# A change to a kernel

A Trainium2 kernel in Tile for eight cores. Each change is traced through the code before it is run; then its result is given, and at the end why.

## The inputs

From the reference program:

~~~python
kernel_name = 'mk_adj_ffn_d1_adj_r2_b4f3a0'
_drawn_inputs = setup_float32
def setup_float32(seed: int=0):
    np.random.seed(seed)
    _w = jnp.asarray
    def _rec_inputs():
        import jax
        import jax.numpy as jnp
        _gk = jax.random.key(0)
        x = -0.0002928 + 1 * jax.random.normal(jax.random.fold_in(_gk, 1), (3327, 256), jnp.float32)
        _a = jax.random.bernoulli(jax.random.fold_in(_gk, 2), 0.00480914, (3327, 3327))
        _af = _a.astype(jnp.float32)
        adj = _af
        return (x, adj)
    x, adj = _rec_inputs()
    def _L0_gnn_setup():
        import jax, jax.numpy as jnp
        import numpy as np
        N = 4096
        D_IN = 256
        HEADS = 8
        DPH = 256 // HEADS
        EDGE_P = 0.01
        key = jax.random.key(0)
        k1, k2, k3 = jax.random.split(key, 3)
        H = jax.random.normal(k1, (N, D_IN), dtype=jnp.float32)
        adj = (jax.random.uniform(k2, (N, N)) < EDGE_P).astype(jnp.float32)
        limit = float(np.sqrt(6.0 / (D_IN + DPH)))
        W = jax.random.uniform(k3, (HEADS, D_IN, DPH), jnp.float32, -limit, limit)
        b = jnp.zeros((HEADS, DPH), jnp.float32)
        return {'H': H, 'adj': adj, 'W': W, 'b': b}
    _L0_gnn_all = _L0_gnn_setup()
    _L0_gnn_in = {k: v for k, v in _L0_gnn_all.items() if k in ('W', 'b')}
    del _L0_gnn_all
    def _L0_ffn_setup():
        import jax, jax.numpy as jnp
        import numpy as np
        B, S, D, H, E = (4, 512, 256, 1024, 8)
        key = jax.random.key(0)
        ks = jax.random.split(key, 7)
        scale = 1.0 / np.sqrt(D)
        return {'x': jax.random.normal(ks[0], (B, S, D), dtype=jnp.float32), 'Wg': jax.random.normal(ks[1], (D, E), dtype=jnp.float32) * scale, 'bg': jnp.zeros((E,), dtype=jnp.float32), 'W1': jax.random.normal(ks[2], (E, D, H), dtype=jnp.float32) * scale, 'b1': jnp.zeros((E, H), dtype=jnp.float32), 'W2': jax.random.normal(ks[3], (E, H, D), dtype=jnp.float32) * (1.0 / np.sqrt(H)), 'b2': jnp.zeros((E, D), dtype=jnp.float32)}
    _L0_ffn_all = _L0_ffn_setup()
    _L0_ffn_in = {k: v for k, v in _L0_ffn_all.items() if k in ('Wg', 'bg', 'W1', 'b1', 'W2', 'b2')}
    del _L0_ffn_all
    return {'x': x, 'adj': adj, 'L0_gnn_W': _L0_gnn_in['W'], 'L0_gnn_b': _L0_gnn_in['b'], 'L0_ffn_Wg': _L0_ffn_in['Wg'], 'L0_ffn_bg': _L0_ffn_in['bg'], 'L0_ffn_W1': _L0_ffn_in['W1'], 'L0_ffn_b1': _L0_ffn_in['b1'], 'L0_ffn_W2': _L0_ffn_in['W2'], 'L0_ffn_b2': _L0_ffn_in['b2']}
def setup_float32(seed=0):
    import zlib
    import numpy as np
    out = dict(_drawn_inputs(seed))
    spreads = {'L0_gnn_b': (0.0, 0.403),
     'L0_ffn_bg': (0.0, 0.721),
     'L0_ffn_b1': (0.0, 0.8),
     'L0_ffn_b2': (0.0, 0.8)}
    factors = {}
    for name, (base, spread) in spreads.items():
        noise = np.random.default_rng([zlib.crc32(name.encode()), seed]).standard_normal(out[name].shape)
        drawn = base * np.exp(spread * noise) if base else spread * noise
        out[name] = jnp.asarray(drawn.astype(out[name].dtype))
    for name, factor in factors.items():
        out[name] = (out[name] * factor).astype(out[name].dtype)
    return out
def setup_inputs():
    return {k: jnp.asarray(v).astype(jnp.bfloat16) for k, v in setup_float32(0).items()}
~~~

## The kernel

This version passes the check below.

~~~python
import numpy as np
import ml_dtypes
import concourse.bass as bass
import concourse.tile as tile
from concourse import mybir
from concourse.kernels.custom_comms.mesh import tile_mesh_allgather_device
F32, BF16, F16, I32 = mybir.dt.float32, mybir.dt.bfloat16, mybir.dt.float16, mybir.dt.int32
ALU = mybir.AluOpType
ACTF = mybir.ActivationFunctionType
AX = mybir.AxisListType
ET = mybir.EngineType
N, D, E, H = 3327, 256, 8, 1024
TP, NT = 104, 4
R = TP * NT
NC = 26
GROUPS = [(0, 2)] + [(c, c + 4) for c in range(2, 26, 4)]
CAP = 64
NOV = 6
NB = E + NOV
NQ = NB // 2
SLOTS = NB * CAP
FAR = 4096.0
EPS = 1e-5
def row_start(r):
    return r * (N - R) // 7
def input_shard_spec():
    return {}
def _consts():
    c = np.zeros((128, 128 + TP + 128 + 128 + 32), np.float32)
    c[:, :128] = np.eye(128)
    k, m = np.meshgrid(np.arange(TP), np.arange(TP), indexing="ij")
    c[:TP, 128:128 + TP] = (k < m)
    c[:, 128 + TP:256 + TP] = 1.0
    c[:, 256 + TP:384 + TP] = 1.0 / D
    c[:, 384 + TP:] = np.tile(CAP * np.arange(E), NT)
    h = np.zeros((128, SLOTS + TP), np.float16)
    h[:, :SLOTS] = np.arange(SLOTS)
    h[:TP, SLOTS:] = np.eye(TP)
    w8 = np.tile(8.0 - np.arange(E), NT)
    jr = np.repeat(np.arange(NOV), E)
    thr = np.tile(np.arange(1, NOV + 1) * CAP, E)
    ex = np.tile(np.arange(E), NOV)
    k64 = CAP * np.arange(E) - (FAR + CAP * (E - 1))
    f = np.concatenate([w8, jr, thr, ex, np.ones(E), k64])
    f = np.broadcast_to(f, (128, f.size))
    f = np.concatenate([f, np.arange(128)[:, None] + 128 * np.arange(NQ)[None, :]], axis=1)
    return c.astype(ml_dtypes.bfloat16), h, np.ascontiguousarray(f.astype(np.float32))
def kernel(tc, ins, outs):
    nc = tc.nc
    V, S, G, PE = nc.vector, nc.scalar, nc.gpsimd, nc.tensor
    out = outs[0]
    x, adj = ins["x"], ins["adj"]
    cb, ch, cf = _consts()
    cb_d = nc.inline_tensor(cb, name="cb")
    ch_d = nc.inline_tensor(ch, name="ch")
    cf_d = nc.inline_tensor(cf, name="cf")
    pid = nc.sync.partition_id()
    start = nc.sync.snap((pid * (N - R)) // 7, min_val=0, max_val=N - R)
    with (
        tc.sbuf_pool(name="const", bufs=1) as cp,
        tc.sbuf_pool(name="big", bufs=1) as bp,
        tc.sbuf_pool(name="work", bufs=3) as wp,
        tc.psum_pool(name="pp", bufs=1) as pp,
        tc.manual_schedule(),
    ):
        S.preload_act_table_set("natural_log_exp_and_others")
        cbf = cp.tile([128, cb.shape[1]], BF16, name="cbf")
        ident = cbf[:, 0:128]
        tri = cbf[0:TP, 128:128 + TP]
        ones = cbf[:, 128 + TP:256 + TP]
        onesd = cbf[:, 256 + TP:384 + TP]
        e64row = cbf[0:1, 384 + TP:416 + TP]
        xr = bp.tile([128, NC, D], BF16, name="xr")
        at = bp.tile([128, NC, R], BF16, name="at")
        def load_x(g):
            c0, c1 = GROUPS[g]
            lo, hi = c0 * 128, min(c1 * 128, N)
            full = (hi - lo) // 128
            nc.sync.dma_start(xr[:, c0:c0 + full, :],
                              x[lo:lo + full * 128, :].rearrange("(c p) d -> p c d", p=128))
            if lo + full * 128 < hi:
                nc.sync.dma_start(xr[:, c1 - 1, :], x[N - 128:N, :])
        def load_adj(g):
            c0, c1 = GROUPS[g]
            lo, hi = c0 * 128, min(c1 * 128, N)
            if hi - lo < (c1 - c0) * 128:
                nc.sync.dma_start_transpose(at[:, c0:c1 - 1, :], adj[bass.ds(start, R), lo:lo + (c1 - 1 - c0) * 128])
                nc.sync.dma_start_transpose(at[:, c1 - 1:c1, :], adj[bass.ds(start, R), N - 128:N])
            else:
                nc.sync.dma_start_transpose(at[:, c0:c1, :], adj[bass.ds(start, R), lo:hi])
        xl = bp.tile([TP, NT, D], BF16, name="xl")
        gw = cp.tile([128, 2, 8, 32], BF16, name="gw")
        gwf = [gw[:, k, :, :].rearrange("p h e -> p (h e)") for k in range(2)]
        br = cp.tile([82, 128], BF16, name="br")
        wg = cp.tile([128, 2, E], BF16, name="wg")
        gb = cp.tile([1, 2, D], BF16, name="gb")
        bg = cp.tile([TP, E], BF16, name="bg")
        cfs = cp.tile([128, cf.shape[1]], F32, name="cfs")
        chs = cp.tile([128, ch.shape[1]], F16, name="chs")
        G.dma_start(br[0:64, :], ins["L0_ffn_b1"][:, :].rearrange("e (c p) -> (e c) p", p=128))
        G.dma_start(br[64:80, :], ins["L0_ffn_b2"][:, :].rearrange("e (c p) -> (e c) p", p=128))
        G.dma_start(br[80:82, :], ins["L0_gnn_b"][:, :].rearrange("h e -> (h e)").rearrange("(c p) -> c p", p=128))
        G.dma_start(wg[:], ins["L0_ffn_Wg"][:, :].rearrange("(k p) e -> p k e", p=128))
        G.dma_start(gb[:], ins["L0_gnn_b"][:, :].rearrange("h e -> (h e)").unsqueeze(0).unsqueeze(0)
                    .broadcast_to([1, 2, D]))
        G.dma_start(bg[:], ins["L0_ffn_bg"][:].unsqueeze(0).broadcast_to([TP, E]))
        load_x(0)
        load_x(1)
        load_adj(0)
        nc.sync.dma_start(cbf[:], cb_d[:, :])
        for k in range(2):
            nc.sync.dma_start(gw[:, k, :, :],
                              ins["L0_gnn_W"][:, k * 128:(k + 1) * 128, :].rearrange("h p e -> p h e"))
        load_x(2)
        load_adj(1)
        nc.sync.dma_start(xl[:], x[bass.ds(start, R), :].rearrange("(t p) d -> p t d", t=NT))
        load_x(3)
        load_adj(2)
        load_x(4)
        load_adj(3)
        load_x(5)
        load_adj(4)
        load_x(6)
        load_adj(5)
        load_adj(6)
        nc.sync.dma_start(cfs[:], cf_d[:, :])
        nc.sync.dma_start(chs[:], ch_d[:, :])
        iota = chs[:, 0:SLOTS]
        ident16 = chs[0:TP, SLOTS:SLOTS + TP]
        w8v = cfs[0:TP, 0:32].rearrange("p (t e) -> p t e", e=E)
        jrs = cfs[:, 32:80].rearrange("p (j e) -> p j e", e=E)
        thrs = cfs[:, 80:128].rearrange("p (e i) -> p e i", i=NOV)
        exs = cfs[:, 128:176].rearrange("p (j e) -> p j e", e=E)
        on8 = cfs[:, 176:184]
        k64 = cfs[0:TP, 184:192]
        iop = cfs[:, 192:192 + NQ]
        w1 = bp.tile([128, E, 2, H], BF16, name="w1")
        w2 = bp.tile([128, E, 8, D], BF16, name="w2")
        for e in range(E):
            nc.sync.dma_start(w1[:, e, :, :], ins["L0_ffn_W1"][e].rearrange("(k p) h -> p k h", p=128))
            nc.sync.dma_start(w2[:, e, :, :], ins["L0_ffn_W2"][e].rearrange("(c p) d -> p c d", p=128))
        wov1 = bp.tile([128, 4, 2, H], BF16, name="wov1")
        wov2 = bp.tile([128, 4, 8, D], BF16, name="wov2")
        xn = bp.tile([128, NC, D], BF16, name="xn")
        zt = bp.tile([128, 2, R], BF16, name="zt")
        epst = cp.tile([128, 1], F32, name="epst")
        G.memset(epst[:], EPS)
        warm = cp.tile([128, 512], BF16, name="warm")
        V.memset(warm[:], 0.0)
        zrow = warm[0:1, 0:32]
        x2 = [pp.tile([TP, 2, D], F32, name=f"x2{i}") for i in range(2)]
        def misc(shape, dtype, name):
            return pp.tile(shape, dtype, name=name, tag="misc")
        wps = misc([128, 512], F32, "wps")
        for _ in range(15):
            PE.matmul(wps[:], lhsT=warm[:, 0:128], rhs=warm[:], start=True, stop=True)
        def rstd_of(var, n, p, tag):
            r = wp.tile([p, n], F32, name="rstd", tag=tag)
            S.activation(r[:], var, ACTF.Ln, bias=epst[0:p, :])
            S.activation(r[:], r[:], ACTF.Exp, scale=-0.5)
            return r
        NE = "AAGAAVGAAAGAA"
        def stats(g):
            c0, c1 = GROUPS[g]
            n = c1 - c0
            st = wp.tile([128, n, 6], F32, name="st", tag="st")
            mv = wp.tile([128, n, 2], F32, name="mv", tag="mv")
            for i in range(n):
                V.bn_stats(st[:, i, :], xr[:, c0 + i, :])
            for i in range(n):
                V.bn_aggr(mv[:, i, :], st[:, i, :])
            rstd = rstd_of(mv[:, :, 1], n, 128, "rstd")
            nmr = wp.tile([128, n], F32, name="nmr", tag="nmr")
            V.scalar_tensor_tensor(nmr[:], mv[:, :, 0], -1.0, rstd[:], op0=ALU.mult, op1=ALU.mult)
            return mv, rstd, nmr
        def norm(g, sts):
            mv, rstd, nmr = sts
            c0, c1 = GROUPS[g]
            for c in range(c0, c1):
                i = c - c0
                m = NE[c % 13]
                if m == "A":
                    S.activation(xn[:, c, :], xr[:, c, :], ACTF.Identity,
                                 bias=nmr[:, i:i + 1], scale=rstd[:, i:i + 1])
                else:
                    (V if m == "V" else G).tensor_scalar(
                        xn[:, c, :], xr[:, c, :], mv[:, i, 0:1], rstd[:, i:i + 1],
                        op0=ALU.subtract, op1=ALU.mult)
                if c == NC - 1:
                    V.memset(xn[0:1, c, :], 0.0)
        nbc = cp.tile([128, E, 10], F32, name="nbc")
        gbc = cp.tile([128, 2], F32, name="gbc")
        xlt = bp.tile([128, 2, R], BF16, name="xlt")
        wgh = cp.tile([128, 2, 2, E], BF16, name="wgh")
        gh = cp.tile([128, 2, 2, E], BF16, name="gh")
        with (
            tc.psum_pool(name="ptr", bufs=2) as ptr,
            tc.psum_pool(name="pz", bufs=1) as pz,
        ):
            zps = [pz.tile([128, R], F32, name=f"zps{k}") for k in range(2)]
            def mac(c):
                for k in range(2):
                    PE.matmul(zps[k][:], lhsT=xn[:, c, k * 128:(k + 1) * 128], rhs=at[:, c, :],
                              start=(c == 0), stop=(c == NC - 1))
            def split(dst, src):
                V.tensor_copy(dst[:, 0, :, :], src)
                V.tensor_tensor(dst[:, 1, :, :], src, dst[:, 0, :, :], op=ALU.subtract)
            pr = {}
            def prep_a():
                pr["cm"] = misc([128, 128], BF16, "cmpb")
                PE.transpose(pr["cm"][:, 0:82], br[:], ident[0:82, 0:82])
                pr["wtp"] = ptr.tile([128, 2, D], BF16, name="wtp", tag="tr")
                for a in range(2):
                    for k in range(2):
                        PE.transpose(pr["wtp"][:, a, k * 128:(k + 1) * 128], gwf[k][:, a * 128:(a + 1) * 128], ident)
            def prep_b():
                pb = pr["cm"]
                V.tensor_scalar(nbc[:, :, 0:8], pb[:, 0:64].rearrange("p (e c) -> p e c", c=8),
                                -1.0, None, op0=ALU.mult)
                V.tensor_scalar(nbc[:, :, 8:10], pb[:, 64:80].rearrange("p (e c) -> p e c", c=2),
                                -1.0, None, op0=ALU.mult)
                V.tensor_copy(gbc[:], pb[:, 80:82])
                pr["wt"] = cp.tile([128, 2, D], BF16, name="wt")
                S.copy(pr["wt"][:], pr["wtp"][:])
            def prep_c():
                pr["cm"] = misc([128, E], F32, "cm")
                for k in range(2):
                    PE.matmul(pr["cm"][:], lhsT=onesd, rhs=wg[:, k, :], start=(k == 0), stop=(k == 1))
                pr["xl"] = ptr.tile([128, 2, R], BF16, name="xltp", tag="tr")
                for k in range(2):
                    for t in range(NT):
                        PE.transpose(pr["xl"][:, k, t * TP:(t + 1) * TP], xl[:, t, k * 128:(k + 1) * 128],
                                     ident[0:TP, 0:TP])
            def prep_d():
                wgc = cp.tile([128, 2, E], F32, name="wgc")
                V.tensor_tensor(wgc[:], wg[:], pr["cm"][:].unsqueeze(1).broadcast_to([128, 2, E]), op=ALU.subtract)
                split(wgh, wgc[:])
                for k in range(2):
                    S.activation(xlt[:, k, :], pr["xl"][:, k, :], ACTF.Identity, bias=gbc[:, k:k + 1])
            def prep_e():
                gp = misc([128, 2, E], F32, "gp")
                wt = pr["wt"]
                for k in range(2):
                    for a in range(2):
                        for h in range(2):
                            PE.matmul(gp[:, k, :], lhsT=wt[:, a, k * 128:(k + 1) * 128], rhs=wgh[:, h, a, :],
                                      start=(a == 0 and h == 0), stop=(a == 1 and h == 1))
                pr["gp"] = gp
            def prep_f():
                gs = cp.tile([128, 2, E], F32, name="gs")
                V.tensor_copy(gs[:], pr["gp"][:])
                split(gh, gs[:])
            def prep_x2():
                for i in range(2):
                    PE.matmul(x2[i][:].rearrange("p t d -> p (t d)"), lhsT=ones[0:1, 0:TP],
                              rhs=gb[:].rearrange("p t d -> p (t d)"), start=True, stop=False)
                    for u in range(2):
                        PE.matmul(x2[i][:, u, :], lhsT=ident[0:TP, 0:TP], rhs=xl[:, 2 * i + u, :],
                                  start=False, stop=False)
            def prep_lg():
                lg = misc([TP, NT, E], F32, "lg")
                PE.matmul(lg[:].rearrange("p t e -> p (t e)"), lhsT=ones[0:1, 0:TP], rhs=zrow,
                          start=True, stop=False)
                for t in range(NT):
                    for k in range(2):
                        for h in range(2):
                            PE.matmul(lg[:, t, :], lhsT=xlt[:, k, t * TP:(t + 1) * TP], rhs=wgh[:, h, k, :],
                                      start=False, stop=False)
                return lg
            sts = {}
            NG = len(GROUPS)
            for g in range(NG + 1):
                if g < NG:
                    sts[g] = stats(g)
                if g >= 1:
                    norm(g - 1, sts.pop(g - 1))
                if g == 3:
                    prep_b()
                if g == 4:
                    prep_d()
                if g == 5:
                    prep_f()
                if g >= 1:
                    for c in range(*GROUPS[g - 1]):
                        mac(c)
                if g == 2:
                    prep_a()
                if g == 3:
                    prep_c()
                    prep_x2()
                if g == 4:
                    prep_e()
                if g == 5:
                    lg = prep_lg()
            V.tensor_copy(zt[:, 0, :], zps[0][:])
            S.copy(zt[:, 1, :], zps[1][:])
        xn2 = bp.tile([TP, NT, D], BF16, name="xn2")
        P = bp.tile([TP, NT, SLOTS], BF16, name="P")
        PT = bp.tile([128, NQ, R], BF16, name="PT")
        slB = bp.tile([128, 2, R], F16, name="slB")
        xs = bp.tile([128, NQ, 2, 128], BF16, name="xs")
        yb = bp.tile([128, NQ, D], BF16, name="yb")
        with (
            tc.psum_pool(name="ph", bufs=2) as ph,
            tc.psum_pool(name="p1", bufs=1) as p1,
        ):
            st2 = cp.tile([TP, NT, 6], F32, name="st2")
            mv2 = cp.tile([TP, NT, 2], F32, name="mv2")
            for t in range(NT):
                for k in range(2):
                    PE.matmul(x2[t // 2][:, t % 2, :], lhsT=zt[:, k, t * TP:(t + 1) * TP], rhs=gwf[k],
                              start=False, stop=(t % 2 == 1 and k == 1))
            for t in range(NT):
                for k in range(2):
                    for h in range(2):
                        PE.matmul(lg[:, t, :], lhsT=zt[:, k, t * TP:(t + 1) * TP], rhs=gh[:, h, k, :],
                                  start=False, stop=(t == NT - 1 and k == 1 and h == 1))
            def dummies(n):
                d = ph.tile([128, 512], F32, name="dmy", tag="hp")
                for _ in range(n):
                    PE.matmul(d[:], lhsT=warm[:, 0:128], rhs=warm[:], start=True, stop=True)
            dummies(12)
            for t in range(NT):
                V.bn_stats(st2[:, t, :], x2[t // 2][:, t % 2, :])
            for t in range(NT):
                V.bn_aggr(mv2[:, t, :], st2[:, t, :])
            rstd2 = rstd_of(mv2[:, :, 1], NT, TP, "rstd2")
            l = cp.tile([TP, NT, E], F32, name="l")
            V.tensor_tensor(l[:], lg[:], rstd2[:].unsqueeze(2).broadcast_to([TP, NT, E]), op=ALU.mult)
            nmr2 = cp.tile([TP, NT], F32, name="nmr2")
            V.tensor_tensor(l[:], l[:], bg[:].unsqueeze(1).broadcast_to([TP, NT, E]), op=ALU.add)
            V.scalar_tensor_tensor(nmr2[:], mv2[:, :, 0], -1.0, rstd2[:], op0=ALU.mult, op1=ALU.mult)
            mx = cp.tile([TP, NT], F32, name="mx")
            V.tensor_reduce(mx[:], l[:], axis=AX.X, op=ALU.max)
            for t in range(NT):
                S.activation(xn2[:, t, :], x2[t // 2][:, t % 2, :], ACTF.Identity,
                             bias=nmr2[:, t:t + 1], scale=rstd2[:, t:t + 1])
            def bct(a, p=TP):
                return a.unsqueeze(2).broadcast_to([p, NT, E])
            oh = cp.tile([TP, NT, E], F32, name="oh")
            ohb = cp.tile([TP, NT, E], BF16, name="ohb")
            fi = cp.tile([TP, NT], F32, name="fi")
            V.tensor_tensor(oh[:], l[:], bct(mx[:]), op=ALU.is_equal)
            V.tensor_tensor(oh[:], oh[:], w8v, op=ALU.mult)
            V.tensor_reduce(fi[:], oh[:], axis=AX.X, op=ALU.max)
            V.tensor_tensor(ohb[:], w8v, bct(fi[:]), op=ALU.is_equal)
            cnt = misc([128, 2, 32], F32, "cnt")
            rk = cnt[0:TP, 0, :].rearrange("p (t e) -> p t e", e=E)
            PE.matmul(cnt[0:TP, 0, :], lhsT=ones[0:1, 0:TP], rhs=e64row, start=True, stop=False)
            PE.matmul(cnt[0:TP, 0, :], lhsT=tri, rhs=ohb[:].rearrange("p t e -> p (t e)"), start=False, stop=False)
            for t in range(NT - 1):
                PE.matmul(rk[:, t + 1:, :], lhsT=ones[0:TP, 0:TP],
                          rhs=ohb[:, t:t + 1, :].broadcast_to([TP, NT - 1 - t, E]),
                          start=False, stop=(t == NT - 2))
            for t in range(NT):
                PE.matmul(cnt[:, 1, 0:E], lhsT=ones[0:TP, :], rhs=ohb[:, t, :], start=(t == 0), stop=(t == NT - 1))
            dummies(6)
            lim = cp.tile([TP, NT], F32, name="lim")
            V.tensor_scalar(lim[:], fi[:], -float(CAP), float(CAP * (E + 1)), op0=ALU.mult, op1=ALU.add)
            dl = cp.tile([TP, NT, E], F32, name="dl")
            V.tensor_tensor(dl[:], l[:], bct(mx[:]), op=ALU.subtract)
            S.activation(dl[:], dl[:], ACTF.Exp)
            rs = cp.tile([TP, NT, E], F32, name="rs")
            rr = cp.tile([TP, NT], F32, name="rr")
            V.tensor_tensor(rs[:], rk, ohb[:], op=ALU.mult)
            V.tensor_reduce(rr[:], rs[:], axis=AX.X, op=ALU.add)
            um = cp.tile([TP, NT], F32, name="um")
            slo = cp.tile([TP, NT], F32, name="slo")
            V.tensor_tensor(um[:], rr[:], lim[:], op=ALU.is_ge)
            V.scalar_tensor_tensor(slo[:], um[:], FAR, rr[:], op0=ALU.mult, op1=ALU.add)
            M = E * CAP
            for lo, hi in ((0, 128), (128, M)):
                for t in range(NT):
                    V.tensor_scalar(P[:, t, lo:hi], iota[0:TP, lo:hi], slo[:, t:t + 1], None, op0=ALU.is_equal)
            ge = cp.tile([128, E, NOV], F32, name="ge")
            ke = cp.tile([128, E], F32, name="ke")
            ki = cp.tile([128, E], F32, name="ki")
            kx = cp.tile([128, E], F32, name="kx")
            kb = cp.tile([TP, E], F32, name="kb")
            shi = cp.tile([TP, NT], F32, name="shi")
            sl16 = cp.tile([TP, 2, NT], F16, name="sl16")
            se = cp.tile([TP, NT], F32, name="se")
            def slot_tables():
                V.tensor_tensor(ge[:], cnt[:, 1, 0:E].unsqueeze(2).broadcast_to([128, E, NOV]), thrs, op=ALU.is_gt)
                V.tensor_reduce(se[:], dl[:], axis=AX.X, op=ALU.add)
                V.tensor_reduce(ke[:], ge[:], axis=AX.X, op=ALU.add)
                with nc.allow_low_precision(reason="score in fp16"):
                    V.reciprocal(sl16[:, 1, :], se[:])
                V.tensor_tensor_scan(ki[:], on8, ke[:], 0.0, op0=ALU.mult, op1=ALU.add)
                V.tensor_tensor(kx[:], ki[:], ke[:], op=ALU.subtract)
                V.scalar_tensor_tensor(kb[:], kx[0:TP, :], float(CAP), k64, op0=ALU.mult, op1=ALU.subtract)
                V.tensor_tensor(rs[:], ohb[:], kb[:].unsqueeze(1).broadcast_to([TP, NT, E]), op=ALU.mult)
                V.tensor_reduce(shi[:], rs[:], axis=AX.X, op=ALU.add)
                V.tensor_tensor(shi[:], shi[:], rr[:], op=ALU.add)
                V.scalar_tensor_tensor(shi[:], um[:], -FAR, shi[:], op0=ALU.mult, op1=ALU.add)
                V.tensor_tensor(sl16[:, 0, :], slo[:], shi[:], op=ALU.min)
            a0 = cp.tile([128, NOV, E], F32, name="a0")
            a1 = cp.tile([128, NOV, E], F32, name="a1")
            bov = cp.tile([128, NOV, 10], F32, name="bov")
            bpr = cp.tile([128, NOV, 10, E], F32, name="bpr")
            exf = cp.tile([1, NOV], F32, name="exf")
            exi = cp.tile([1, NOV + 1], I32, name="exi")
            def overflow_tables():
                def bj(a):
                    return a.unsqueeze(1).broadcast_to([128, NOV, E])
                V.tensor_tensor(a0[:], jrs, bj(kx[:]), op=ALU.is_ge)
                V.tensor_tensor(a1[:], jrs, bj(ki[:]), op=ALU.is_ge)
                V.tensor_tensor(a0[:], a0[:], a1[:], op=ALU.subtract)
                G.tensor_tensor(bpr[:], a0[:].unsqueeze(2).broadcast_to([128, NOV, 10, E]),
                                nbc[:].rearrange("p e c -> p c e").unsqueeze(1).broadcast_to([128, NOV, 10, E]),
                                op=ALU.mult)
                V.tensor_tensor(a1[0:1], a0[0:1], exs[0:1], op=ALU.mult)
                V.tensor_reduce(exf[:], a1[0:1], axis=AX.X, op=ALU.add)
                V.tensor_copy(exi[:, 0:NOV], exf[:])
                V.tensor_copy(exi[:, NOV:NOV + 1], ki[0:1, E - 1:E])
                V.tensor_reduce(bov[:], bpr[:], axis=AX.X, op=ALU.add)
                for t in range(NT):
                    V.tensor_scalar(P[:, t, M:], iota[0:TP, M:], shi[:, t:t + 1], None, op0=ALU.is_equal)
            def broadcast_slots():
                for j in range(2):
                    sp = misc([128, R], F32, "sp")
                    for t in range(NT):
                        PE.matmul(sp[:, t * TP:(t + 1) * TP], lhsT=sl16[:, j, t:t + 1].broadcast_to([TP, 128]),
                                  rhs=ident16, start=True, stop=True)
                    S.copy(slB[:, j, :], sp[:])
            def unsort_table(q):
                V.scalar_tensor_tensor(PT[:, q, :], slB[:, 0, :], iop[:, q:q + 1], slB[:, 1, :],
                                       op0=ALU.is_equal, op1=ALU.mult)
            def sort(q):
                xp = p1.tile([128, 2, 128], F32, name="xp", tag="xp")
                for k in range(2):
                    for t in range(NT):
                        PE.matmul(xp[:, k, :], lhsT=xn2[:, t, k * 128:(k + 1) * 128],
                                  rhs=P[:, t, q * 128:(q + 1) * 128], start=(t == 0), stop=(t == NT - 1))
                S.copy(xs[:, q, :, :], xp[:])
            hts, yss = {}, {}
            def load_overflow(j0, j1):
                _, exv = nc.values_load_multi_w_load_instructions(
                    exi[0:1, j0:j1], engines=(ET.SP,), min_val=0, max_val=E - 1)
                for j in range(j0, j1):
                    ev = exv[j - j0]
                    nc.sync.dma_start(wov1[:, j % 4, :, :], ins["L0_ffn_W1"][bass.ds(ev, 1)]
                                      .rearrange("o (k p) h -> p (o k) h", p=128))
                    nc.sync.dma_start(wov2[:, j % 4, :, :], ins["L0_ffn_W2"][bass.ds(ev, 1)]
                                      .rearrange("o (c p) d -> p (o c) d", p=128))
            def weights(b):
                if b < E:
                    return w1[:, b], w2[:, b], nbc[:, b, :]
                return wov1[:, (b - E) % 4], wov2[:, (b - E) % 4], bov[:, b - E, :]
            def ffn1(b):
                w1e, _, nb = weights(b)
                q, i = divmod(b, 2)
                hp = ph.tile([128, 8, CAP], F32, name="hp", tag="hp")
                ht = wp.tile([128, 8, CAP + 1], BF16, name="ht", tag="ht")
                hts[b] = ht
                for c in range(8):
                    for k in range(2):
                        PE.matmul(hp[:, c, :], lhsT=w1e[:, k, c * 128:(c + 1) * 128],
                                  rhs=xs[:, q, k, i * CAP:(i + 1) * CAP], start=(k == 0), stop=(k == 1))
                G.tensor_scalar(ht[:, :, CAP], nb[:, 0:8], -1.0, None, op0=ALU.mult)
                V.tensor_tensor(ht[:, :, 0:CAP], hp[:], nb[:, 0:8].unsqueeze(2).broadcast_to([128, 8, CAP]),
                                op=ALU.max)
            def ffn2(b):
                _, w2e, nb = weights(b)
                q, i = divmod(b, 2)
                ht = hts.pop(b)
                yp = (misc([128, 2, CAP + 1], F32, "yp1") if i else
                      p1.tile([128, 2, CAP + 1], F32, name="yp", tag="yp"))
                for d in range(2):
                    for c in range(8):
                        PE.matmul(yp[:, d, :], lhsT=w2e[:, c, d * 128:(d + 1) * 128], rhs=ht[:, c, :],
                                  start=(c == 0), stop=(c == 7))
                c1 = wp.tile([128, 2], F32, name="c1", tag="c1")
                V.tensor_tensor(c1[:], yp[:, :, CAP], nb[:, 8:10], op=ALU.subtract)
                if i == 0:
                    yss[q] = wp.tile([128, 2, 128], BF16, name="ysq", tag="ysq")
                for d in range(2):
                    S.activation(yss[q][:, d, i * CAP:(i + 1) * CAP], yp[:, d, 0:CAP], ACTF.Identity,
                                 bias=c1[:, d:d + 1])
            def back(q):
                ysq = yss.pop(q)
                yt = p1.tile([128, D], BF16, name="yt", tag="yt")
                for d in range(2):
                    PE.transpose(yt[:, d * 128:(d + 1) * 128], ysq[:, d, :], ident)
                S.copy(yb[:, q, :], yt[:])
            def unsort(q):
                for t in range(NT):
                    PE.matmul(x2[t // 2][:, t % 2, :], lhsT=PT[:, q, t * TP:(t + 1) * TP], rhs=yb[:, q, :],
                              start=False, stop=(q >= NQ - 2 and t % 2 == 1), skip_group_check=True)
            NB0, NQ0 = NB - 2, NQ - 1
            sort(0)
            for b in range(NB0 + 4):
                if b < NB0:
                    ffn1(b)
                    if b % 2 == 0 and b // 2 + 1 < NQ0:
                        sort(b // 2 + 1)
                if 0 <= b - 1 < NB0:
                    ffn2(b - 1)
                if b == 0:
                    slot_tables()
                if b == 1:
                    broadcast_slots()
                if b == 2:
                    unsort_table(0)
                if b == 3:
                    overflow_tables()
                    load_overflow(0, 4)
                if b % 2 == 1 and 1 <= b // 2 < NQ0:
                    unsort_table(b // 2)
                if b >= 3 and (b - 3) % 2 == 0 and (b - 3) // 2 < NQ0:
                    back((b - 3) // 2)
                if b >= 4 and (b - 4) % 2 == 0 and (b - 4) // 2 < NQ0:
                    unsort((b - 4) // 2)
            nov = nc.values_load(exi[0:1, NOV:NOV + 1], engines=(ET.PE, ET.DVE, ET.Activation, ET.Pool, ET.SP),
                                 min_val=0, max_val=NOV)
            with tc.If(nov > NOV - 2):
                load_overflow(NOV - 2, NOV)
                unsort_table(NQ - 1)
                sort(NQ - 1)
                for b in (NB - 2, NB - 1):
                    ffn1(b)
                for b in (NB - 2, NB - 1):
                    ffn2(b)
                back(NQ - 1)
                unsort(NQ - 1)
            fin = bp.tile([TP, NT * D], BF16, name="fin")
            S.copy(fin[:, 0:2 * D], x2[0][:].rearrange("p t d -> p (t d)"))
            V.tensor_copy(fin[:, 2 * D:], x2[1][:].rearrange("p t d -> p (t d)"))
        every = bp.tile([TP, 8, NT * D], BF16, name="every")
        tile_mesh_allgather_device(tc, every[:], fin[:], "R p f -> S p R f", replica_groups=[list(range(8))])
        for r in range(8):
            (nc.sync if r % 2 == 0 else nc.scalar).dma_start(
                out[row_start(r):row_start(r) + R, :].rearrange("(t p) d -> p t d", t=NT),
                every[:, r, :].rearrange("p (t d) -> p t d", t=NT))
~~~

## The check

Each version is built for the chip and then run in the instruction-level simulator with its race detector on. The run must end, and the outputs must be finite and agree with the reference within bounds. A version can fail by a data race, a semaphore race, a deadlock, NaN or inf, wrong values, a read of memory that it has not written, or a refusal by the build. The simulator fills memory that was never written with NaN and refuses most reads of bytes that still belong to an earlier tile. Tile gives a tile its slot at its first write; tiles of one tag take their slots in the order in which the code first writes them, while other ready work may be reordered; a deadlock over slots is found when the kernel is built.

## Change 1, to the kernel above

~~~diff
--- before.py
+++ after.py
@@ -106,21 +106,21 @@
         G.dma_start(bg[:], ins["L0_ffn_bg"][:].unsqueeze(0).broadcast_to([TP, E]))
         load_x(0)
         load_x(1)
+        load_x(2)
         load_adj(0)
         nc.sync.dma_start(cbf[:], cb_d[:, :])
+        load_x(3)
+        load_adj(1)
         for k in range(2):
             nc.sync.dma_start(gw[:, k, :, :],
                               ins["L0_gnn_W"][:, k * 128:(k + 1) * 128, :].rearrange("h p e -> p h e"))
-        load_x(2)
-        load_adj(1)
+        load_x(4)
+        load_adj(2)
         nc.sync.dma_start(xl[:], x[bass.ds(start, R), :].rearrange("(t p) d -> p t d", t=NT))
-        load_x(3)
-        load_adj(2)
-        load_x(4)
+        load_x(5)
+        load_x(6)
         load_adj(3)
-        load_x(5)
         load_adj(4)
-        load_x(6)
         load_adj(5)
         load_adj(6)
         nc.sync.dma_start(cfs[:], cf_d[:, :])
@@ -169,9 +169,13 @@
                 V.bn_stats(st[:, i, :], xr[:, c0 + i, :])
             for i in range(n):
                 V.bn_aggr(mv[:, i, :], st[:, i, :])
+            return mv
+        def scales(g, mv):
+            n = GROUPS[g][1] - GROUPS[g][0]
             rstd = rstd_of(mv[:, :, 1], n, 128, "rstd")
             nmr = wp.tile([128, n], F32, name="nmr", tag="nmr")
-            V.scalar_tensor_tensor(nmr[:], mv[:, :, 0], -1.0, rstd[:], op0=ALU.mult, op1=ALU.mult)
+            G.tensor_tensor(nmr[:], mv[:, :, 0], rstd[:], op=ALU.mult)
+            G.tensor_scalar(nmr[:], nmr[:], -1.0, None, op0=ALU.mult)
             return mv, rstd, nmr
         def norm(g, sts):
             mv, rstd, nmr = sts
@@ -271,9 +275,11 @@
             NG = len(GROUPS)
             for g in range(NG + 1):
                 if g < NG:
-                    sts[g] = stats(g)
+                    mv = stats(g)
                 if g >= 1:
                     norm(g - 1, sts.pop(g - 1))
+                if g < NG:
+                    sts[g] = scales(g, mv)
                 if g == 3:
                     prep_b()
                 if g == 4:
@@ -380,42 +386,48 @@
             shi = cp.tile([TP, NT], F32, name="shi")
             sl16 = cp.tile([TP, 2, NT], F16, name="sl16")
             se = cp.tile([TP, NT], F32, name="se")
-            def slot_tables():
-                V.tensor_tensor(ge[:], cnt[:, 1, 0:E].unsqueeze(2).broadcast_to([128, E, NOV]), thrs, op=ALU.is_gt)
-                V.tensor_reduce(se[:], dl[:], axis=AX.X, op=ALU.add)
-                V.tensor_reduce(ke[:], ge[:], axis=AX.X, op=ALU.add)
-                with nc.allow_low_precision(reason="score in fp16"):
-                    V.reciprocal(sl16[:, 1, :], se[:])
-                V.tensor_tensor_scan(ki[:], on8, ke[:], 0.0, op0=ALU.mult, op1=ALU.add)
-                V.tensor_tensor(kx[:], ki[:], ke[:], op=ALU.subtract)
-                V.scalar_tensor_tensor(kb[:], kx[0:TP, :], float(CAP), k64, op0=ALU.mult, op1=ALU.subtract)
-                V.tensor_tensor(rs[:], ohb[:], kb[:].unsqueeze(1).broadcast_to([TP, NT, E]), op=ALU.mult)
-                V.tensor_reduce(shi[:], rs[:], axis=AX.X, op=ALU.add)
-                V.tensor_tensor(shi[:], shi[:], rr[:], op=ALU.add)
-                V.scalar_tensor_tensor(shi[:], um[:], -FAR, shi[:], op0=ALU.mult, op1=ALU.add)
-                V.tensor_tensor(sl16[:, 0, :], slo[:], shi[:], op=ALU.min)
             a0 = cp.tile([128, NOV, E], F32, name="a0")
             a1 = cp.tile([128, NOV, E], F32, name="a1")
             bov = cp.tile([128, NOV, 10], F32, name="bov")
             bpr = cp.tile([128, NOV, 10, E], F32, name="bpr")
             exf = cp.tile([1, NOV], F32, name="exf")
             exi = cp.tile([1, NOV + 1], I32, name="exi")
-            def overflow_tables():
-                def bj(a):
-                    return a.unsqueeze(1).broadcast_to([128, NOV, E])
-                V.tensor_tensor(a0[:], jrs, bj(kx[:]), op=ALU.is_ge)
+            def bj(a):
+                return a.unsqueeze(1).broadcast_to([128, NOV, E])
+            def recip():
+                with nc.allow_low_precision(reason="score in fp16"):
+                    V.reciprocal(sl16[:, 1, :], se[:])
+            def last_tables():
+                yield V.tensor_tensor(ge[:], cnt[:, 1, 0:E].unsqueeze(2).broadcast_to([128, E, NOV]), thrs,
+                                      op=ALU.is_gt)
+                yield V.tensor_reduce(ke[:], ge[:], axis=AX.X, op=ALU.add)
+                yield V.tensor_tensor_scan(ki[:], on8, ke[:], 0.0, op0=ALU.mult, op1=ALU.add)
+                yield V.tensor_tensor(kx[:], ki[:], ke[:], op=ALU.subtract)
                 V.tensor_tensor(a1[:], jrs, bj(ki[:]), op=ALU.is_ge)
-                V.tensor_tensor(a0[:], a0[:], a1[:], op=ALU.subtract)
+                yield V.tensor_tensor(a0[:], jrs, bj(kx[:]), op=ALU.is_ge)
+                V.scalar_tensor_tensor(kb[:], kx[0:TP, :], float(CAP), k64, op0=ALU.mult, op1=ALU.subtract)
+                V.tensor_copy(exi[:, NOV:NOV + 1], ki[0:1, E - 1:E])
+                yield V.tensor_tensor(a0[:], a0[:], a1[:], op=ALU.subtract)
+                V.tensor_tensor(rs[:], ohb[:], kb[:].unsqueeze(1).broadcast_to([TP, NT, E]), op=ALU.mult)
                 G.tensor_tensor(bpr[:], a0[:].unsqueeze(2).broadcast_to([128, NOV, 10, E]),
                                 nbc[:].rearrange("p e c -> p c e").unsqueeze(1).broadcast_to([128, NOV, 10, E]),
                                 op=ALU.mult)
-                V.tensor_tensor(a1[0:1], a0[0:1], exs[0:1], op=ALU.mult)
-                V.tensor_reduce(exf[:], a1[0:1], axis=AX.X, op=ALU.add)
-                V.tensor_copy(exi[:, 0:NOV], exf[:])
-                V.tensor_copy(exi[:, NOV:NOV + 1], ki[0:1, E - 1:E])
-                V.tensor_reduce(bov[:], bpr[:], axis=AX.X, op=ALU.add)
+                yield V.tensor_tensor(a1[0:1], a0[0:1], exs[0:1], op=ALU.mult)
+                V.tensor_reduce(shi[:], rs[:], axis=AX.X, op=ALU.add)
+                yield V.tensor_reduce(exf[:], a1[0:1], axis=AX.X, op=ALU.add)
+                V.tensor_tensor(shi[:], shi[:], rr[:], op=ALU.add)
+                yield V.tensor_copy(exi[:, 0:NOV], exf[:])
+                load_overflow(0, 4)
+                V.scalar_tensor_tensor(shi[:], um[:], -FAR, shi[:], op0=ALU.mult, op1=ALU.add)
+                yield V.tensor_reduce(se[:], dl[:], axis=AX.X, op=ALU.add)
+                V.tensor_tensor(sl16[:, 0, :], slo[:], shi[:], op=ALU.min)
+                yield recip()
+                broadcast_slots()
                 for t in range(NT):
-                    V.tensor_scalar(P[:, t, M:], iota[0:TP, M:], shi[:, t:t + 1], None, op0=ALU.is_equal)
+                    yield V.tensor_scalar(P[:, t, M:], iota[0:TP, M:], shi[:, t:t + 1], None, op0=ALU.is_equal)
+                yield V.tensor_reduce(bov[:], bpr[:], axis=AX.X, op=ALU.add)
+                for q in range(NQ - 1):
+                    yield unsort_table(q)
             def broadcast_slots():
                 for j in range(2):
                     sp = misc([128, R], F32, "sp")
@@ -488,29 +500,26 @@
                     PE.matmul(x2[t // 2][:, t % 2, :], lhsT=PT[:, q, t * TP:(t + 1) * TP], rhs=yb[:, q, :],
                               start=False, stop=(q >= NQ - 2 and t % 2 == 1), skip_group_check=True)
             NB0, NQ0 = NB - 2, NQ - 1
+            LAG = 7
             sort(0)
-            for b in range(NB0 + 4):
+            fill = last_tables()
+            for b in range(NB0 + 1):
                 if b < NB0:
                     ffn1(b)
                     if b % 2 == 0 and b // 2 + 1 < NQ0:
                         sort(b // 2 + 1)
-                if 0 <= b - 1 < NB0:
+                if b >= 1:
                     ffn2(b - 1)
-                if b == 0:
-                    slot_tables()
-                if b == 1:
-                    broadcast_slots()
-                if b == 2:
-                    unsort_table(0)
-                if b == 3:
-                    overflow_tables()
-                    load_overflow(0, 4)
-                if b % 2 == 1 and 1 <= b // 2 < NQ0:
-                    unsort_table(b // 2)
-                if b >= 3 and (b - 3) % 2 == 0 and (b - 3) // 2 < NQ0:
+                for _ in range(3 if b else 1):
+                    next(fill, None)
+                if b >= 3 and b % 2 == 1:
                     back((b - 3) // 2)
-                if b >= 4 and (b - 4) % 2 == 0 and (b - 4) // 2 < NQ0:
-                    unsort((b - 4) // 2)
+                if b >= LAG:
+                    unsort(b - LAG) if b - LAG < NQ0 - 1 else None
+            for _ in fill:
+                pass
+            back(NQ0 - 1)
+            unsort(NQ0 - 1)
             nov = nc.values_load(exi[0:1, NOV:NOV + 1], engines=(ET.PE, ET.DVE, ET.Activation, ET.Pool, ET.SP),
                                  min_val=0, max_val=NOV)
             with tc.If(nov > NOV - 2):
~~~

### Trace

1. Diff, hunk by hunk.
 - Loads on `nc.sync` are reordered: x groups move earlier, and `xr`, `at`, `cbf`, `gw`, `xl` are the targets.
 - `stats` is split. `scales` makes `rstd` and `nmr` (pool `wp`, bufs=3), with `nmr` now from two GpSimd instructions.
 - The group loop runs `stats(g)`, `norm(g-1)`, `scales(g, mv)`.
 - `slot_tables` and `overflow_tables` become a generator, `last_tables`, which also holds `load_overflow(0, 4)`, `broadcast_slots` (PSUM tag `misc`), the overflow columns of `P`, `bov`, and `unsort_table(0..5)`.
 - The main loop runs b = 0..12, draws 1 then 3 yields per trip, and uses `LAG = 7`; `back(5)` and `unsort(5)` follow it.

2. Is any load lost? `GROUPS` has 7 entries: (0,2), (2,6), ..., (22,26). In the new order x is loaded as 0,1 | 2 | 3 | 4 | 5,6, and adj as 0 | 1 | 2 | 3,4,5,6. All fourteen are there, and so are `cbf`, both `gw` halves and `xl`. Every target is disjoint from the others, so the order carries no data. Could two transpose streams overlap, which the Trainium skill's DMA page says silently corrupts both? Every `dma_start_transpose` is on `nc.sync`, which is one stream.

3. `scales`. `G.tensor_tensor(nmr[:], mv[:, :, 0], rstd[:], op=ALU.mult)` has only SBUF operands in F32, shapes [128, n], with no PSUM, so GpSimd may run it. `mv` is written by `bn_aggr` in `stats(g)`, and `rstd` by the Exp in `rstd_of`. The second line, `G.tensor_scalar(nmr[:], nmr[:], -1.0, None, ...)`, reads what the first wrote on the same engine. Could Q7 cores get out of step here? The GPSIMD page warns of a read of partitions that a different core wrote; here each core reads its own 16 partitions, and Tile tracks the read after write on `nmr` besides. The value is -(mean·rstd), as before.

4. Group loop by hand.
 - g=0: stats(0), no norm, `sts[0] = scales(0, mv)`.
 - g=1: stats(1) rebinds `mv`; `norm(0, sts.pop(0))` uses the tuple that holds the old `mv`; then scales(1).
 - g=3: stats(3), norm(2), scales(3), prep_b.
 - g=7: stats skipped, norm(6) pops `sts[6]`, scales skipped.
 
 Can slots of `wp` run out? At g, live `mv` tiles are g-1 and g, two of three. `rstd` and `nmr` of g are written after norm(g-1), again at most two. ScalarE order is norm(g-1), then Ln and Exp of g; VectorE order is stats(g), then the V part of norm(g-1), which needs `rstd` g-1 already issued in the previous trip. No engine waits on something behind itself.

5. The generator's yields, counted:
 1 `ge`, 2 `ke`, 3 `ki`, 4 `kx`, 5 `a0` (with `a1` before it), 6 `a0-a1` (with `kb`, `exi[NOV]`), 7 `a1[0:1]` (with `rs`, `bpr`), 8 `exf` (with `shi` reduce), 9 `exi[0:6]` (with `shi+rr`), 10 `se` (with `load_overflow`, `shi` minus FAR), 11 `recip` (with `sl16[:,0]`), 12 to 15 `P` columns from M (with `broadcast_slots` before 12), 16 `bov`, 17 to 22 `unsort_table(0..5)`.
 After trip b, 1+3b yields are drawn: b=0 gives 1, b=2 gives 7, b=3 gives 10, b=4 gives 13, b=5 gives 16, b=6 gives 19, b=7 gives 22.

6. Does each value exist before its reader inside the generator? `a1` is computed from `ki` (3) before the subtraction (6), and its row 0 is overwritten only at 7, after that. `bpr` on GpSimd reads `a0`, final at 6. `rs` was consumed into `rr` before the loop, so its rewrite at 7 is harmless. `se` (10) precedes `recip` (11); `dl` holds its Exp result and is not rewritten. `shi` goes reduce, add, FAR, min, then P compare, in that order. `sl16` has both halves written by 11, before `broadcast_slots`. `exi[0:6]` at 9 precedes `load_overflow(0, 4)` at 10. The names `load_overflow`, `broadcast_slots` and `unsort_table` are defined below the generator, but its body runs only from `next(fill, None)`, after all of them are bound.

7. Does `sort` read overflow columns of `P` too soon? `sort(b // 2 + 1)` at b=6 is sort(4), columns 512 to 639, the first past M = 512. Yields 12 to 15 complete by b=5. sort(5) comes at b=8. `ffn1(8)` at b=8 reads `bov` (16, by b=5) and `wov1[:, 0]` (issued at b=3). In time. In the `If`, sort(6) reads columns 768 to 895, within the same compare, as SLOTS = 896.

8. PSUM tag `misc`, one slot. `cnt` is last read by `ge` at b=0. The next tile of the tag is `yp1` of `ffn2(1)` at b=2. Then `yp1` of `ffn2(3)` at b=4, then both `sp` tiles in yield 12, also at b=4 but after `ffn2(3)`, then `yp1` of `ffn2(5)` at b=6. `ffn2(3)`'s readers (`c1` on VectorE, the two activations) are issued before the `sp` matmuls. `sp` 1 waits for `S.copy` of `sp` 0, which waits for only those matmuls. Is there a cycle through VectorE? The `sp` matmuls need `sl16` from yield 11, earlier on VectorE's queue than P's compares; nothing earlier on VectorE needs `sp`. None.

9. `back` and `unsort`. `ffn2(2q)` and `ffn2(2q+1)` run at b=2q+1 and 2q+2; `back(q)` at b=2q+3, so b=3,5,7,9,11 for q=0..4. The first `unsort` is b=7: unsort(0), with PT[0] from yield 17 (b=6). Then b=8: 1, b=9: 2, b=10: 3 (back(3) at b=9), b=11: 4, with back(4) just before in the same trip. At b=12, 5 < 5 is false, so no call. After the loop back(5) follows `ffn2(11)` of b=12, and unsort(5) has PT[5] from yield 22. All six are added once.
 Live `ysq` tiles stay at two or fewer against three slots; `yb` and `PT` are indexed by q, so the longer lag reuses nothing.

10. Accumulation in `x2`. The late `unsort` matmuls use `start=False`, and no other tile shares the `x2` banks (each tile is 2·256·4 = 2048 bytes, a full bank), so no zero region clears them. PSUM total is 2 + 1 + 2 + 3 = 8 banks, as unchanged pools show.

11. GpSimd and VectorE cross waits: `bov` on VectorE (16) needs `bpr` on GpSimd, issued at b=2 behind only the `ht` column writes of ffn1(0..2). The `ht` column of ffn1(8) needs `bov`, issued earlier. `ht` has three slots and is consumed one trip later. No cycle. In the `If`, `load_overflow(4, 6)` reuses `wov` slots 0 and 1 after ffn2(8) and ffn2(9), issued long before; Tile orders the rewrite.

12. Weighing: nothing traced fails. The riskiest new access is sort(4)'s read of `P` columns from 512, closed by `for _ in range(3 if b else 1)`, which draws yield 15 at b=5. Next is unsort(4) right after back(4) at b=11, closed by the order of those calls. The arithmetic is the same, only moved. The forecast is a pass.

Verdict before the run: it passes the check (chance of passing: 93 in 100).

### Result

The version passed the check.

## Why change 1 passed

A near version read memory that it had not written, or went out of bounds:

~~~text
concourse.bass_interp.WorkerFailure: Worker process crashed during simulation: 1 (exit code 1), 2 (exit code 1), 3 (exit code 1), 4 (exit code 1), 5 (exit code 1), 6 (exit code 1), 7 (exit code 1), 8 (exit code 1)
Worker 1 raised RuntimeError: Attempt to read data for sbuf tensor yb_470 (id: 66) accessed memory that's uninitialized
(The other workers' errors are in this exception's `raised`, and on stderr.)
~~~

From that version to this one:

~~~diff
--- before.py
+++ after.py
@@ -516,10 +516,9 @@
                     back((b - 3) // 2)
                 if b >= LAG:
-                    unsort(b - LAG) if b - LAG < NQ0 else None
+                    unsort(b - LAG) if b - LAG < NQ0 - 1 else None
             for _ in fill:
                 pass
             back(NQ0 - 1)
-            for q in range(NB0 + 1 - LAG, NQ0):
-                unsort(q)
+            unsort(NQ0 - 1)
             nov = nc.values_load(exi[0:1, NOV:NOV + 1], engines=(ET.PE, ET.DVE, ET.Activation, ET.Pool, ET.SP),
                                  min_val=0, max_val=NOV)
~~~

The place that broke in the near version was the last pair of the main loop, block 5 of `yb`. `back(q)` writes `yb[:, q, :]` and `unsort(q)` reads it, so `back(q)` must be issued first.

Inside the loop `back((b - 3) // 2)` runs at b = 3, 5, 7, 9, 11, which covers q = 0 to 4. `back(5)` would need b = 13, but `range(NB0 + 1)` with `NB0` = 12 ends at 12. It therefore comes only after the loop, as `back(NQ0 - 1)`.

The near version tested `b - LAG < NQ0`. At b = 12 that is 5 < 6, so `unsort(5)` was issued before `back(5)`. Its trailing `range(NB0 + 1 - LAG, NQ0)` is `range(6, 6)`, which is empty. The message names an uninitialised read of `yb_470`, which fits `rhs=yb[:, q, :]` at q = 5; the message does not print the block index.

This version tests `b - LAG < NQ0 - 1`, so 5 < 5 is false, and `unsort(NQ0 - 1)` follows `back(NQ0 - 1)`. The deciding rule is the checker's, shown by the message: a plain matmul's read of bytes never written is refused, and a write issued later does not help.

The trace in hindsight. Step 9 decided it: "At b=12, 5 < 5 is false, so no call. After the loop back(5)". That is the exact guard the near version lacked.

The recounts agree: 22 yields, yield 15 drawn by b=5 before sort(4) at b=6, yield 17 by b=6 before unsort(0) at b=7, and 8 PSUM banks. Step 12 ranked the sort(4) read as riskiest, with unsort(4) after back(4) next; the near version's failure lay one pair later, which step 9 had closed.

The pass settles the simulator's view of the GpSimd `nmr` pair and of the `misc` order; the chip was not run.

To carry over. When a software-pipelined loop is shortened and its consumer gets a different lag from its producer, list the trips of both for the last index, and check that each guard and each trailing call issues the write before the read.
